# A change to a kernel

A Trainium2 kernel in raw Bass. Each change is traced through the code before it is run; then its result is given, and at the end why.

## The inputs

From the reference program:

~~~python
kernel_name = 'mk_vit_tower_cls_d1_tok_img256_r4_f965d7'
~~~

The reference program's inputs, by name, type and shape:

~~~text
x: float32 [32, 64, 64, 3]
cls_tok: float32 [1, 1, 64]
L0_tok_fc0_w: float32 [3, 32]
L0_tok_fc0_b: float32 [32]
L0_tok_sw0: float32 [32, 32, 20, 20]
L0_tok_cw0: float32 [32, 32]
L0_tok_cb0: float32 [32]
L0_tok_sw1: float32 [32, 32, 20, 20]
L0_tok_cw1: float32 [32, 32]
L0_tok_cb1: float32 [32]
L0_tok_sw2: float32 [32, 32, 20, 20]
L0_tok_cw2: float32 [32, 32]
L0_tok_cb2: float32 [32]
L0_tok_sw3: float32 [32, 32, 20, 20]
L0_tok_cw3: float32 [32, 32]
L0_tok_cb3: float32 [32]
L0_tok_fc1_w: float32 [32, 64]
L0_tok_fc1_b: float32 [64]
L0_tok_fc2_w: float32 [64, 1]
L0_tok_fc2_b: float32 [1]
L0_attn_w_qkv: float32 [64, 192]
L0_attn_b_qkv: float32 [192]
L0_attn_w_proj: float32 [64, 64]
L0_attn_b_proj: float32 [64]
L0_ffn_gate_w: float32 [64, 64]
L0_ffn_lattice_weights: float32 [64, 64, 64]
L0_ffn_out_w: float32 [64, 64]
L0_ffn_out_b: float32 [64]
L0_ffn_ln_g: float32 [64]
L0_ffn_ln_b: float32 [64]
~~~

## The kernel

This version passes the check below. Parts that the changes do not touch are left out, as marked.

~~~python
from contextlib import ExitStack
import concourse.bass as bass
from concourse import mybir
NIMG, GRID, CH, MODES, LAYERS = 32, 64, 32, 20, 4
FC = 64
RI = 2
B4 = 4
NG = 4
GIMG = B4 * NG
PASSES = NIMG // GIMG
PIX = GRID * GRID
BANK = 512
# ... lines 13 to 31 left out
TABLE = EH0 + 4 * Q
TOK = GRID + 1
HEADS, HD = 8, 8
EXPERTS, TOPK = 64, 6
RADIUS = 32
EH = EXPERTS // 2
EPS = 1e-5
NT = NIMG * TOK
BC = 4
NC = NIMG // BC
CT = BC * TOK
NZ = 5
ZT = NT // NZ
VH = HD + 1
LW = EXPERTS + 2
SENTINEL = -3.0e38
LB = 8
LK = NIMG // LB
PAIRS = EXPERTS // 2
PROJECT_AT = [(k + 2) * PAIRS + 8 + 2 * i for k in range(LK - 1) for i in range(LB // BC)]
ADD_AT = [n + 2 for n in PROJECT_AT]
CENTRE_AT = [(k + 2) * PAIRS + 14 for k in range(LK - 1)]
FINISH_AT = [(k + 2) * PAIRS + 20 for k in range(LK - 1)]
# ... lines 55 to 61 stand in the diff
CONST_LOADS = 8
F32, BF16 = mybir.dt.float32, mybir.dt.bfloat16
ALU = mybir.AluOpType
ACT = mybir.ActivationFunctionType
AX = mybir.AxisListType
class Count:
    def __init__(self, sem, per_turn, unit=1, credit=0):
        self.sem, self.stride, self.unit, self.credit = sem, per_turn * unit, unit, credit
class Steps:
    def __init__(self, eng):
        self.eng, self.turn = eng, 0
    def wait(self, count, done):
        value = self.turn * count.stride + done * count.unit + count.credit
# ... lines 75 to 78 left out
def vit_kernel(nc, coords_w, coords_c, expand0, fc0_t, tables, spec_w, fc1_w, fc1_b, fc2_w, fc2_b,
# ... lines 80 to 83 left out
    with ctx:
# ... lines 85 to 88 left out
        X = sb("X", [128, NG, B4, 4, 4, GRID])
# ... lines 90 to 108 left out
        ident = sb("ident", [128, 128])
        TABLES = sb("TABLES", [128, LAYERS, TABLE])
# ... lines 111 to 120 left out
        GATE, WO, OB = sb("GATE", [GRID, EXPERTS]), sb("WO", [128, GRID]), sb("OB", [TOK, GRID])
        LNG, LNB = sb("LNG", [TOK, GRID]), sb("LNB", [TOK, GRID])
        HM = sb("HM", [GRID, HEADS])
# ... lines 124 to 126 left out
        TR = work[:, 5120:10240].rearrange("p (r a b c) -> p r a b c", r=2, a=B4, b=MODES)
        PSALL = ctx.enter_context(nc.psum_tensor("PSALL", [128, 8, BANK], F32))
        PS = [PSALL[:, i, :] for i in range(8)]
# ... lines 130 to 150 left out
        ho_out = Count(sem("hidden_stored"), NG, unit=128)
        arena = X[:].rearrange("p g b q c w -> p (g b q c w)")
        H = arena[0:TOK, 0:2048].rearrange("p (b d) -> p b d", b=NIMG)
        Y = arena[0:TOK, 2048:6144].rearrange("p (b t d) -> p b t d", b=NIMG, t=2)
        TMP = arena[0:TOK, 6144:8192].rearrange("p (b d) -> p b d", b=NIMG)
        YT = arena[:, 8192:8192 + NT]
        QTW = arena[:, 10272:10272 + NT + 128]
        QT = QTW[0:GRID, 0:NT]
        KT = arena[0:GRID, 12352:12352 + NT]
        V = T1[0:TOK, 0].rearrange("p a b -> p (a b)")[:, 0:NIMG * HEADS * VH].rearrange("p (b h e) -> p b h e", b=NIMG, h=HEADS)
        VZ = T1[:, 0].rearrange("p a b -> p (a b)")
        O = T1[0:TOK, 1].rearrange("p a b -> p (a b)")[:, 0:2048].rearrange("p (b d) -> p b d", b=NIMG)
        modes_mem = TR.rearrange("p r a b c -> p (r a b c)")
        sw_mem = SW[:].rearrange("p a b c -> p (a b c)")
        KMZ = sw_mem[:, 8320:8320 + 2 * HEADS * CT].rearrange("p (r h t) -> p r h t", r=2, h=HEADS)
        KM = KMZ[0:GRID]
        HT = HEADS * TOK
        PR = sw_mem[0:TOK, 0:4 * HT].rearrange("p (r h t) -> p r h t", r=4, h=HEADS)
        PTZ = sw_mem[:, 4 * HT:6 * HT].rearrange("p (r h t) -> p r h t", r=2, h=HEADS)
# ... lines 170 to 180 stand in the diff
        PARTS3 = sw_mem[:, 0:NT].bitcast(BF16).rearrange("p (g t) -> p g t", g=2)
        REST = sw_mem[:, 6 * HT + 1024:6 * HT + 1024 + 2 * NT].rearrange("p (g t) -> p g t", g=2)
        WE = spec_mem[:, 0:EXPERTS // 2 * GRID].rearrange("p (e d) -> p e d", d=GRID)
        SEL = sw_mem[:, 6 * HT:6 * HT + 1024].bitcast(BF16).rearrange("p (e n) -> p e n", n=128)
        SQ = T1[0:TOK].rearrange("p s a b -> p (s a b)")[:, 0:NIMG * GRID].rearrange("p (b d) -> p b d", b=NIMG)
        M8 = spec_mem[0:TOK, 2560:2560 + NIMG * 8].rearrange("p (b e) -> p b e", b=NIMG)
        smx = sb("smx", [TOK, NIMG, HEADS])
        emx = sb("emx", [TOK, NIMG, HEADS])
        rden = sb("rden", [TOK, NIMG, HEADS])
        st = sb("st", [TOK, 4, NIMG])
        h_in, last_h_in, tail_w = sem("tokens_loaded"), sem("last_tokens_loaded"), sem("tail_weights_loaded")
        middle_h_in, wide_zeroed = sem("middle_tokens_loaded"), sem("qkv_rows_zeroed")
        hidden_tokens = hid_scr.rearrange("p g b (h w) -> h (p g b) w", w=GRID)
# ... lines 194 to 197 left out
        high_ready, rest_ready, mid_ready, lo_ready = sem("high_ready"), sem("rest_ready"), sem("middle_ready"), sem("low_ready")
# ... lines 199 to 204 left out
        chosen, weighed, ln_ready, scaled = sem("chosen"), sem("chosen_weighed"), sem("last_layernorm_ready"), sem("last_scaled")
# ... lines 206 to 209 left out
        km_ready, s_full, s_ready = sem("masked_keys_ready"), sem("scores_full"), sem("scores_ready")
# ... lines 211 to 216 left out
        le_ready, lx_ready, sc_ready = sem("shifted_logits_ready"), sem("exp_logits_ready"), sem("expert_scores_ready")
# ... lines 218 to 241 left out
        def tail_tensor(pe):
            pe.wait_ge(tail_w, 16 * TAIL_LOADS)
            pe.wait_ge(wide_zeroed, 1)
            def transposes(c, src, width, dst, full):
                for i in range(BC):
                    m = pe.transpose(dst[0:width, i * TOK:(i + 1) * TOK], src(c * BC + i), ident[0:TOK, 0:TOK])
# ... lines 248 to 264 left out
            def outside_sums(c):
# ... lines 266 to 268 left out
                pe.matmul(PS[5 + c % 2][0:TOK, 0:BC * GRID].rearrange("p (b h e) -> p b h e", b=BC, h=HEADS), OUTSIDE[:],
                          V[:, c * BC:(c + 1) * BC, :, 0:HD], start=True, stop=True).then_inc(nv_full, 1)
            for i in range(6):
                pe.matmul(PS[7], ident[:], TABLES[:, :, 0:128], start=True, stop=True)
            for c in range(NC + 2):
                if c < NC:
# ... lines 275 to 278 left out
                if 1 <= c <= NC:
# ... lines 280 to 282 left out
            def scores(b):
                if b == 0:
                    pe.wait_ge(q_ready, NC)
                    pe.wait_ge(k_ready, NC)
                    pe.wait_ge(v_ready, NC)
                    pe.wait_ge(yt_ready, NC)
                    pe.wait_ge(nv_ready, NC)
                    pe.wait_ge(ones_set, 1)
                if b % BC == 0:
                    pe.wait_ge(km_ready, HEADS * (b // BC + 1))
# ... lines 293 to 302 left out
            def turn_probs(b):
# ... lines 304 to 306 left out
                for h in range(HEADS):
                    m = pe.transpose(PTP[0:TOK, h // 4, h % 4 * TOK:(h % 4 + 1) * TOK], PR[:, b % 4, h, :],
                                     ident[0:TOK, 0:TOK])
                m.then_inc(pt_full, 1)
            def values(b):
# ... lines 312 to 314 left out
                for h in range(HEADS):
                    at, v = (b % BC * HEADS + h) * VH, (b * HEADS + h) * VH
                    m = pe.matmul(PS[6][0:TOK, at:at + HEADS * VH], PTZ[:, b % 2, h, :], VZ[:, v:v + HEADS * VH],
# ... lines 318 to 330 left out
            def gate_rows(c):
                if c == 0:
                    pe.wait_ge(pj_ready, (ROWS_AT - 5) // BC)
                elif c == 1:
                    pe.wait_ge(pj_ready, (ROWS_AT - 5) // BC + 1)
                elif c == 2:
                    pe.wait_ge(s_ready, NIMG)
                if c % 2 == 0:
                    pe.wait_ge(y_ready, LK + c * BC // LB + 1)
                if c:
                    pe.wait_ge(lg_ready, c)
                transposes(c, lambda b: Y[:, b].rearrange("p t d -> p (t d)"), 128, PS[7] if c < 2 else PS[0], gt_full)
            def gate_logits(c):
                pe.wait_ge(gt_ready, c + 1)
                for i in range(BC):
                    b = c * BC + i
                    m = pe.matmul((PS[7] if c < 2 else PS[1])[0:TOK, i * EXPERTS:(i + 1) * EXPERTS], YT[0:GRID, b * TOK:(b + 1) * TOK],
                                  GATE[:], start=True, stop=True)
                m.then_inc(lg_full, 1)
            def score_rows(c):
# ... lines 351 to 357 stand in the diff
                    b = c * BC + i
                    for g in range(2):
                        m = pe.transpose(PS[6 + g][0:3 * EH, i * TOK:(i + 1) * TOK],
                                         SC3[b // LB % 2][:, b % LB, g].rearrange("p t e -> p (t e)"), ident[0:TOK, 0:TOK])
                m.then_inc(st_full, 1)
            for i in range(TAIL_STEPS):
                if i < NIMG:
                    scores(i)
                if LAG <= i < NIMG + LAG:
                    turn_probs(i - LAG)
                if i >= LAG + 1 and i - LAG - 1 < NIMG:
                    values(i - LAG - 1)
                if LAG + 2 < i < NIMG + LAG + 3 and (i - LAG - 3) % BC == BC - 1:
                    project((i - LAG - 3) // BC)
                if LAG + 1 < i < NIMG + LAG + 2 and (i - LAG - 2) % BC == BC - 1:
# ... lines 373 to 386 stand in the diff
            pe.wait_ge(sel_ready, 3 * SELECTED + 1)
            pe.wait_ge(zeros_set, 2)
            def broadcast(n):
                z, ep = n // PAIRS, n % PAIRS
                if ep == 0:
                    pe.wait_ge(lo_ready, -(-(z + 1) * ZT // CT))
                if n >= 4 and n % 2 == 0:
                    pe.wait_ge(zx_ready, n // 2 - 1)
                m = pe.matmul(PS[n % 4][:, 0:ZT], SEL[:, ep % (EH // 2), :], PARTS3[:, 2 * ep // EH, z * ZT:(z + 1) * ZT],
                              start=True, stop=True)
                if n % 2:
                    m.then_inc(bc_full, 1)
            def expert_products(n):
# ... lines 400 to 407 left out
            def output_projection(c):
                pe.wait_ge(lt_ready, -(-(c + 1) * CT // ZT))
                if c == 0:
                    pe.wait_ge(rest_ready, NC)
                if c >= 2:
                    pe.wait_ge(f_ready, c - 1)
                for i in range(BC):
                    b = c * BC + i
                    m = pe.matmul(PS[6 + c % 2][0:TOK, i * GRID:(i + 1) * GRID], LT[:, b * TOK:(b + 1) * TOK], WO[:],
                                  start=True, stop=True)
                m.then_inc(f_full, 1)
            for n in range(0, NZ * PAIRS + 4, 2):
                if n in PROJECT_AT:
                    output_projection(PROJECT_AT.index(n))
                if n < NZ * PAIRS:
                    broadcast(n)
# ... lines 424 to 429 stand in the diff
            act.wait_ge(tail_w, 16 * TAIL_LOADS)
            def feature_rows(c, rows, done):
                act.wait_ge(yt_full, done + c + 1)
                nc.scalar.copy(YT[0:rows, c * CT:(c + 1) * CT], PS[c % 2][0:rows, 0:CT]).then_inc(yt_ready, 1)
            def deviation(n, k):
                a = slice(k * LB, (k + 1) * LB)
                act.wait_ge(var_ready, n * LK + k + 1)
                nc.scalar.activation(st[:, 2, a], st[:, 1, a], ACT.Sqrt).then_inc(dev_ready, 1)
            def mask_keys(c, heads):
                for h in heads:
                    nc.scalar.activation(KM[:, c % 2, h, :], KT[:, c * CT:(c + 1) * CT], ACT.Copy,
                                         scale=HM[:, h:h + 1]).then_inc(km_ready, 1)
            for k in range(LK - 1):
                deviation(0, k)
            feature_rows(0, GRID, 0)
            for c in range(NC):
# ... lines 446 to 450 left out
                if c + 1 < NC:
# ... lines 452 to 456 left out
                nc.scalar.activation(KT[:, c * CT:(c + 1) * CT], PS[3][0:GRID, 0:CT], ACT.Identity, bias=BQK[:, 1:2]
                                     ).then_inc(k_ready, 1)
                if c:
                    outside_sums_out(act, c - 1)
            outside_sums_out(act, NC - 1)
            act.wait_ge(k_ready, NC)
            def exp_logits(k):
                a = slice(k * LB, (k + 1) * LB)
                act.wait_ge(le_ready, k + 1)
                nc.scalar.activation(SC[:, a], SC[:, a], ACT.Exp).then_inc(lx_ready, 1)
            def gate_rows_out(c):
                act.wait_ge(gt_full, c + 1)
                nc.scalar.copy(YT[:, c * CT:(c + 1) * CT], (PS[7] if c < 2 else PS[0])[:, 0:CT]).then_inc(gt_ready, 1)
# ... lines 470 to 476 stand in the diff
                t = slice(c * CT, (c + 1) * CT)
                act.wait_ge(st_full, c + 1)
                nc.scalar.copy(PARTS3[0:3 * EH, :, t], PSALL[0:3 * EH, 6:8, 0:CT]).then_inc(high_ready, 1)
            def middle_part(c):
                t = slice(c * CT, (c + 1) * CT)
                act.wait_ge(rest_ready, c + 1)
                nc.scalar.copy(PARTS3[0:2 * EH, :, t], REST[0:2 * EH, :, t]).then_inc(mid_ready, 1)
            for i in range(TAIL_STEPS):
                if i < NIMG - BC:
                    c, r = i // BC, i % BC
                    if r == 0 and c:
                        act.wait_ge(s_full, c * BC)
# ... lines 489 to 491 left out
                    act.wait_ge(sub_ready, b + 1)
                    nc.scalar.activation(PR[:, b % 4], PR[:, b % 4], ACT.Exp).then_inc(exp_ready, 1)
                    if b % BC == BC - 1:
                        a = slice(b - BC + 1, b + 1)
                        nc.scalar.activation(emx[:, a], smx[:, a], ACT.Exp, scale=-1.0).then_inc(em_ready, 1)
                if i >= LAG and i - LAG < NIMG:
                    b = i - LAG
                    act.wait_ge(pt_full, b + 1)
                    if b >= 2:
                        act.wait_ge(o_full, b - 1)
                    nc.scalar.copy(PT[:, b % 2].rearrange("p (a h) t -> p a (h t)", a=2), PTP[0:TOK]).then_inc(pt_ready, 1)
                if LAG + 1 < i < NIMG + LAG + 2 and (i - LAG - 2) % BC == BC - 1:
# ... lines 504 to 522 stand in the diff
                nc.scalar.copy(LT[:, z * ZT:(z + 1) * ZT], PS[4 + z % 2][:, 0:ZT]).then_inc(lt_ready, 1)
            deviation(2, LK - 1)
        def outside_sums_out(act, c):
            act.wait_ge(nv_full, c + 1)
            nc.scalar.copy(NV[:, c * BC:(c + 1) * BC, :], PS[5 + c % 2][0:TOK, 0:BC * GRID].rearrange("p (b d) -> p b d", b=BC)
                           ).then_inc(nv_ready, 1)
        def turn_out(act, c):
            act.wait_ge(ot_full, c + 1)
            nc.scalar.copy(OT[:, c % 2, :], PS[7][0:GRID, 0:CT]).then_inc(ot_ready, 1)
        def tail_pool(pool):
            pool.wait_ge(tail_w, 16 * TAIL_LOADS)
            def square(n, k):
                a = slice(k * LB, (k + 1) * LB)
                pool.wait_ge(centred, n * LK + k + 1)
                nc.gpsimd.tensor_tensor(Y[:, a, 1, :] if n < 2 else SQ[:, a], TMP[:, a], TMP[:, a], ALU.mult).then_inc(squared, 1)
            pool.wait_ge(mix_full.sem, PASSES * LAYERS * mix_full.stride)
# ... lines 539 to 542 left out
            for g in range(2):
                nc.gpsimd.memset(PARTS3[3 * EH:128, g], 0.0).then_inc(zeros_set, 1)
                pool.wait_ge(zeros_set, g + 1)
            for k in range(LK):
                square(0, k)
            def residual_and_bias(k):
                a = slice(k * LB, (k + 1) * LB)
                nc.gpsimd.tensor_tensor(H[:, a], H[:, a], BP[:].unsqueeze(1).broadcast_to([TOK, LB, GRID]), ALU.add).then_inc(hb_ready, 1)
            def weigh_outside(c):
                a = slice(c * BC, (c + 1) * BC)
                pool.wait_ge(em_ready, c + 1)
                nc.gpsimd.tensor_tensor(NV[:, a].rearrange("p b (h e) -> p (b h) e", h=HEADS),
                                        NV[:, a].rearrange("p b (h e) -> p (b h) e", h=HEADS),
                                        emx[:, a].rearrange("p b h -> p (b h)").unsqueeze(2).broadcast_to([TOK, BC * HEADS, HD]),
                                        ALU.mult).then_inc(nw_ready, 1)
            def chosen_scores(k):
                a = slice(k * LB, (k + 1) * LB)
# ... lines 560 to 570 stand in the diff
            pool.wait_ge(nv_ready, NC)
            for i in range(TAIL_STEPS):
                if i < NIMG:
                    pool.wait_ge(max_ready, i + 1)
                    nc.gpsimd.tensor_tensor(PR[:, i % 4], PR[:, i % 4],
                                            smx[:, i, :].unsqueeze(2).broadcast_to([TOK, HEADS, TOK]),
                                            ALU.subtract).then_inc(sub_ready, 1)
                if i < 3 * SELECTED:
                    r, e = EH * (i // SELECTED), i % SELECTED * 8
                    pool.wait_ge(sub_ready, i + 1)
                    nc.gpsimd.tensor_copy(SEL[r:r + EH].rearrange("p a n -> p (a n)").rearrange("p (e n) -> p e n", e=EH)[:, e:e + 8],
                                          ident[r:r + EH, r + e:r + e + 8].unsqueeze(2).broadcast_to([EH, 8, GRID])
                                          ).then_inc(sel_ready, 1)
                    pool.wait_ge(sel_ready, i + 1)
                if i == 3 * SELECTED:
                    pool.wait_ge(sub_ready, i + 1)
                    nc.gpsimd.memset(SEL[3 * EH:128], 0.0).then_inc(sel_ready, 1)
                    pool.wait_ge(sel_ready, i + 1)
                if i < NIMG and i % LB == 5:
                    residual_and_bias(i // LB)
                if BC <= i <= NIMG and i % BC == min(1, NIMG - i):
# ... lines 592 to 602 stand in the diff
            nc.gpsimd.tensor_tensor(F, Y[:, :, 0, :], OB[:].unsqueeze(1).broadcast_to(whole), ALU.add).then_inc(ob_ready, 1)
            pool.wait_ge(hl_ready, 1)
            for k in range(LK):
                square(2, k)
                if k < LK - 1:
                    a = slice(k * LB, (k + 1) * LB)
                    pool.wait_ge(ln_ready, k + 1)
                    nc.gpsimd.tensor_tensor(TMP[:, a], TMP[:, a], LNG[:].unsqueeze(1).broadcast_to([TOK, LB, GRID]), ALU.mult
                                            ).then_inc(scaled, 1)
                    pool.wait_ge(scaled, k + 1)
                    nc.gpsimd.tensor_tensor(TMP[:, a], TMP[:, a], H[:, a], ALU.add).then_inc(out_ready, 1)
        def tail_vector(dve):
            steps = [0]
            def link(ins):
                steps[0] += 1
                ins.then_inc(dve_step, 1)
                dve.wait_ge(dve_step, steps[0])
            def over(x, n=LB):
                return x.unsqueeze(2).broadcast_to([TOK, n, GRID])
            def rows(x, n):
                return x.unsqueeze(1).broadcast_to([TOK, n, GRID])
            def centre(src, k):
                a = slice(k * LB, (k + 1) * LB)
                link(nc.vector.reduce_sum(st[:, 0, a], src[:, a], AX.X))
                link(nc.vector.tensor_scalar(st[:, 0, a], st[:, 0, a], 1.0 / GRID, None, ALU.mult))
                nc.vector.tensor_tensor(TMP[:, a], src[:, a], over(st[:, 0, a]), ALU.subtract).then_inc(centred, 1)
            def variances(squares, n, k):
                a = slice(k * LB, (k + 1) * LB)
                dve.wait_ge(squared, n * LK + k + 1)
                link(nc.vector.reduce_sum(st[:, 1, a], squares[:, a], AX.X))
                nc.vector.tensor_scalar(st[:, 1, a], st[:, 1, a], 1.0 / GRID, EPS, ALU.mult, ALU.add).then_inc(var_ready, 1)
            def deviations(n, k):
                a = slice(k * LB, (k + 1) * LB)
                dve.wait_ge(dev_ready, n * LK + k + 1)
                link(nc.vector.reciprocal(st[:, 3, a], st[:, 2, a]))
                return a
            def first_norm(k):
                a = deviations(0, k)
                nc.vector.tensor_tensor(Y[:, a, 0, :], TMP[:, a], over(st[:, 3, a]), ALU.mult).then_inc(y_ready, 1)
            def in_head(m):
                if m in (9, 10):
                    if m == 9:
                        dve.wait_ge(fc1_full.sem, fc1_full.stride + GIMG)
# ... lines 646 to 652 left out
            def tail():
# ... lines 654 to 658 left out
                for c in range(NC):
                    heads = lambda x: x.rearrange("p b (h e) -> p b h e", h=HEADS)
# ... lines 661 to 670 left out
                def attended(c):
                    a = slice(c * BC, (c + 1) * BC)
                    heads = lambda x: x.rearrange("p b (h e) -> p (b h) e", h=HEADS)
                    sums = PS[6][0:TOK, 0:BC * HEADS * VH].rearrange("p (n e) -> p n e", e=VH)
                    inverse = rden[:, a, :].rearrange("p b h -> p (b h)")
                    dve.wait_ge(o_full, (c + 1) * BC)
                    nc.vector.reciprocal(inverse.unsqueeze(2), sums[:, :, HD:VH])
                    dve.wait_ge(nw_ready, c + 1)
                    link(nc.vector.tensor_tensor(heads(O[:, a, :]), sums[:, :, 0:HD], heads(NV[:, a, :]), ALU.subtract))
                    nc.vector.tensor_tensor(heads(O[:, a, :]), heads(O[:, a, :]),
                                            inverse.unsqueeze(2).broadcast_to([TOK, BC * HEADS, HD]), ALU.mult).then_inc(o_ready, 1)
# ... lines 682 to 687 left out
                def choice(k, step):
                    a = slice(k * LB, (k + 1) * LB)
                    if step == 0:
                        dve.wait_ge(lg_ready, (k + 1) * LB // BC)
                        for b in range(k * LB, (k + 1) * LB):
                            m = nc.vector.max(M8[:, b, :], LG[:, b, 0:EXPERTS])
                        link(m)
                    if step == 1:
                        link(nc.vector.tensor_tensor(SC[:, a], LG[:, a, 0:EXPERTS],
                                                     M8[:, a, 0:1].broadcast_to([TOK, LB, EXPERTS]), ALU.subtract))
                        dve.sem_inc(le_ready, 1)
                        link(nc.vector.memset(M8[:, a, TOPK:8], SENTINEL))
                    if step in (2, 3):
                        for b in range(k * LB + (step - 2) * BC, k * LB + (step - 1) * BC):
                            m = nc.vector.match_replace(LR[:, b, :], M8[:, b, :], LG[:, b, :], -SENTINEL)
                        link(m)
                    if step == 4:
                        nc.vector.tensor_tensor(TMP[:, a], LR[:, a, 0:EXPERTS], LG[:, a, 0:EXPERTS], ALU.not_equal).then_inc(chosen, 1)
                    if step == 6:
# ... lines 707 to 729 stand in the diff
                            dve.wait_ge(pt_full, i - 3)
                        nc.vector.tensor_tensor(
                            PR[:, i % 4].rearrange("p (a h) t -> p a (h t)", a=2), SPR[i % 2][0:TOK],
                            BAND4[:].unsqueeze(1).broadcast_to([TOK, 2, 4 * TOK]), ALU.mult).then_inc(s_ready, 1)
                        dve.wait_ge(s_ready, i + 1)
                        nc.vector.reduce_max(smx[:, i, :], PR[:, i % 4], AX.X).then_inc(max_ready, 1)
                    if LAG + 1 <= i <= NIMG + LAG and (i - LAG - 1) % BC == BC - 1:
                        attended((i - LAG - 1) // BC)
                    if LAG + 2 < i < NIMG + LAG + 3 and (i - LAG - 3) % BC == BC - 1:
                        residual((i - LAG - 3) // BC)
                    if i >= LN_STEP:
                        k, step = (i - LN_STEP) // LB, (i - LN_STEP) % LB
                        a, past = slice(k * LB, (k + 1) * LB), slice((k - 1) * LB, k * LB)
                        if k < LK and step == 0:
                            dve.wait_ge(pj_ready, (k + 1) * LB // BC)
                            nc.vector.reduce_sum(st[:, 0, a], H[:, a], AX.X).then_inc(sum_ready, 1)
                        if k < LK and step == 1:
                            dve.wait_ge(sum_ready, k + 1)
                            nc.vector.tensor_scalar(st[:, 0, a], st[:, 0, a], 1.0 / GRID, None, ALU.mult).then_inc(mean_ready, 1)
                        if k < LK and step == 2:
                            dve.wait_ge(mean_ready, k + 1)
                            nc.vector.tensor_tensor(TMP[:, a], H[:, a], over(st[:, 0, a]), ALU.subtract).then_inc(centred, 1)
                        if k < LK and step == 5:
                            dve.wait_ge(squared, LK + k + 1)
                            nc.vector.reduce_sum(st[:, 1, a], Y[:, a, 1, :], AX.X).then_inc(square_sum_ready, 1)
                        if k < LK and step == 6:
                            dve.wait_ge(square_sum_ready, k + 1)
                            nc.vector.tensor_scalar(st[:, 1, a], st[:, 1, a], 1.0 / GRID, EPS, ALU.mult, ALU.add).then_inc(var_ready, 1)
                        if 0 < k <= LK and step == 0:
                            dve.wait_ge(dev_ready, LK + k)
                            nc.vector.reciprocal(st[:, 3, past], st[:, 2, past]).then_inc(inverse_ready, 1)
                        if 0 < k <= LK and step in (1, 2):
                            at = slice((k - 1) * LB + (step - 1) * BC, (k - 1) * LB + step * BC)
                            dve.wait_ge(inverse_ready, k)
# ... lines 764 to 775 stand in the diff
                        dve.wait_ge(ob_ready, 1)
                    dve.wait_ge(f_full, c + 1)
                    nc.vector.tensor_tensor(F[:, a, :], PS[6 + c % 2][0:TOK, 0:BC * GRID].rearrange("p (b d) -> p b d", b=BC),
                                            F[:, a, :], ALU.add).then_inc(f_ready, 1)
                def centre_last(k):
                    dve.wait_ge(f_ready, (k + 1) * LB // BC)
                    centre(F, k)
                def finish_last(k):
                    variances(SQ, 2, k)
                    a = deviations(2, k)
                    nc.vector.tensor_tensor(TMP[:, a], TMP[:, a], over(st[:, 3, a]), ALU.mult).then_inc(ln_ready, 1)
                for n in range(0, NZ * PAIRS, 2):
                    z = n // PAIRS
                    dve.wait_ge(bc_full, n // 2 + 1)
                    if n >= ZR:
                        dve.wait_ge(zx_used, (n - ZR) // 2 + 1)
# ... lines 792 to 797 stand in the diff
                        centre_last(CENTRE_AT.index(n))
                    if n in FINISH_AT:
                        finish_last(FINISH_AT.index(n))
                for c in range(len(ADD_AT), NC):
                    add_projection(c)
                centre_last(LK - 1)
                finish_last(LK - 1)
                a = slice(NIMG - LB, NIMG)
                dve.wait_ge(ln_ready, LK)
                link(nc.vector.tensor_tensor(TMP[:, a], TMP[:, a], rows(LNG[:], LB), ALU.mult))
                nc.vector.tensor_tensor(TMP[:, a], TMP[:, a], H[:, a], ALU.add).then_inc(last_ready, 1)
            return in_head, tail
        block = ctx.enter_context(nc.Block())
        @block.sync
        def _(sp):
# ... lines 813 to 816 left out
            for dst, src in [(DW, dft_w), (TABLES, tables)]:
                sp.dma_start(dst[:], src).then_inc(first_consts, 16)
            for dst, src in [(E0, expand0), (F0, fc0_t), (EW, idft_w), (ident, ident_in),
# ... lines 820 to 838 left out
            def layer(p, l):
                if l == 0 and p:
                    sp.wait_ge(ho_out.sem, p * ho_out.stride)
# ... lines 842 to 858 left out
            for p in range(PASSES):
                for l in range(LAYERS):
                    layer(p, l)
                    if l == LAYERS - 1 and p + 1 < PASSES:
# ... lines 863 to 865 left out
                    if l + 1 < LAYERS or p + 1 < PASSES:
                        load_pieces((l + 1) % LAYERS)
                for n in range(NG):
                    if p == PASSES - 1 and n == 1:
                        sp.wait_ge(ho_out.sem, ho_out.stride)
                        sp.dma_start(H[0:1], cls_rows).then_inc(h_in, 16)
                        sp.dma_start(H[1:TOK, 0:GIMG], hidden_tokens[:, 0:GIMG]).then_inc(h_in, 16)
                    if p == PASSES - 1 and n == NG - 1:
                        sp.wait_ge(ho_out.sem, ho_out.stride + 128 * n)
                        sp.dma_start(H[1:TOK, GIMG:NIMG - B4], hidden_tokens[:, GIMG:NIMG - B4]).then_inc(middle_h_in, 16)
                    passes.wait(fc2_ready, B4 * (n + 1))
                    for d in range(4):
                        for q in range(2):
                            sp.dma_start(
                                hid_scr[p, n].rearrange("b (j q d n) -> q d j b n", j=2, q=2, d=4)[q, d],
                                HO[Q * d:Q * d + 2, :, 256 * q:256 * q + 256]).then_inc(ho_out.sem, 16)
                passes.next()
            sp.wait_ge(ho_out.sem, PASSES * NG * 128)
            tail_sync(sp)
        @block.tensor
        def _(pe):
# ... lines 887 to 909 left out
            def dft_rows(l, bank, at, z):
                for kyg in range(KYG):
                    m = pe.matmul(bank[:, at + kyg * KOUT:at + kyg * KOUT + 128],
                                  z[:, 2 * kyg:2 * kyg + 2].rearrange("p y c v -> p (y c v)"), TABLES[:, l, DH0:DH0 + 128],
# ... lines 914 to 935 left out
            def first_pointwise():
                for i in range(OCT):
                    for p in range(4):
                        m = pe.matmul(PS[3][Q * p:Q * p + Q, i * CH:(i + 1) * CH], F0[:, i, :], TABLES[0:CH, 0, 0:CH],
# ... lines 940 to 980 left out
            def inverse_rows(l, n, y):
# ... lines 982 to 988 left out
                for a, b in ((0, 8), (8, MODES // 2)):
                    for z in range(2):
                        for x in range(2):
                            m = pe.matmul(PSALL[64 * z:64 * z + 64, 4 + 2 * x + a // 8, 0:(b - a) * 2 * CH],
                                          TABLES[64 * x:64 * x + 64, l, EH0 + 64 * z:EH0 + 64 * z + 64],
# ... lines 994 to 996 left out
            def pointwise(l, n, t):
                for half in range(2):
# ... lines 999 to 1002 left out
                    for z in range(2):
                        p, bank = 2 * z + half, PS[2 * half + z]
                        row = slice(Q * p, Q * p + Q)
                        for q in range(4):
# ... lines 1007 to 1011 left out
                            else:
                                pe.matmul(bank[col, :], TABLES[row, l, 0:CH],
# ... lines 1014 to 1042 left out
            def keep_busy(count):
                for i in range(count):
                    pe.matmul(spec_bank[0][:, :], ident[:], work[:, 0:BANK], start=True, stop=True)
            def layer(p, l):
# ... lines 1047 to 1053 left out
                for n in range(NG):
                    for t in range(SETS):
                        if n == NG - 1 and t and l < LAYERS - 1:
                            columns(0)
                        if n == NG - 1 and t and l == LAYERS - 1 and p + 1 < PASSES:
# ... lines 1059 to 1073 left out
            for p in range(PASSES):
# ... lines 1075 to 1081 left out
                for m0 in range(GIMG + 1):
                    if m0 < GIMG:
                        for d in range(4):
                            k = 2 * m0 + d // 2
                            if d == 0 and m0 == 0 and p + 1 < PASSES:
# ... lines 1087 to 1103 left out
                    if p + 1 < PASSES:
# ... lines 1105 to 1114 left out
        def _(act):
# ... lines 1116 to 1123 left out
            def mixed(p, l):
# ... lines 1125 to 1130 left out
                if l == 0 and p:
                    act.wait_ge(ho_out.sem, p * ho_out.stride)
                for x in range(2):
                    straight(act, KXD - 1, x)
            def activated(l, n, t, p):
                turn.wait(x_full, 4 * n + 2 * t + p + 1)
                nc.scalar.activation(
                    X[:, n].rearrange("p b (z d) c w -> p d z b (c w)", z=2)[:, p, :, :, 2 * t * GRID:2 * (t + 1) * GRID],
                    PSALL[:, 2 * p:2 * p + 2, :].rearrange("p z (b n) -> p z b n", b=B4),
                    ACT.Gelu, bias=TABLES[:, l, BIAS:BIAS + 1]).then_inc(x_ready.sem, 1)
# ... lines 1141 to 1156 left out
            for p in range(PASSES):
# ... lines 1158 to 1160 left out
                for m in range(GIMG):
# ... lines 1162 to 1169 left out
                    if p + 1 < PASSES:
# ... lines 1171 to 1177 left out
        def _(dve):
# ... lines 1179 to 1234 left out
            for p in range(PASSES):
# ... lines 1236 to 1241 left out
                if p + 1 < PASSES:
                    first_rows_onto_partitions()
                for m in range(GIMG):
                    if m % 4 == 0 and m:
                        passes.wait(ho_out, m // 4)
                    if m == 1 and p + 1 < PASSES:
                        first_weights()
                    if p == PASSES - 1:
# ... lines 1250 to 1253 left out
                if p + 1 < PASSES:
                    passes.wait(ho_out, NG)
# ... lines 1256 to 1270 left out
def constants():
# ... lines 1272 to 1300 left out
    return {
        "dft_w": dft_w.reshape(128, 2, 2 * Q).astype(f), "rows": rows,
        "head_mask": np.kron(np.eye(HEADS, dtype=f), np.ones((HD, 1), f)),
        "outside": 1 - band, "band4": np.tile(band * f(HD ** -0.5), (1, 4)),
        "idft_w": np.pad(idft_w.reshape(128, GRID), ((0, 0), (GRID, GRID))).astype(f), "ident": np.eye(128, dtype=f),
    }
def layout(inputs):
# ... lines 1308 to 1314 left out
    xc = xa.reshape(PASSES, GIMG, 4, 4, 4, SETS, 2, GRID)
    xa = xa.reshape(PASSES, NOCT, OCT, 4, 4, 4, 2, 2, 2, Q)
    d["coords_w"] = xa.transpose(0, 5, 9, 1, 8, 4, 6, 2, 3, 7).reshape(PASSES, 128, NOCT * 1024)
    d["coords_c"] = xc.transpose(0, 4, 3, 5, 2, 1, 6, 7).reshape(PASSES, 128, GIMG * 128)
# ... lines 1319 to 1349 left out
    d["w_expert"] = ffn["lattice_weights"].reshape(EXPERTS // 2, 128, GRID).transpose(1, 0, 2)
# ... lines 1351 to 1353 left out
INS = ["coords_w", "coords_c", "expand0", "fc0_t", "tables", "spec_w", "fc1_w", "fc1_b", "fc2_w", "fc2_b",
       "w_qkv", "b_qk", "b_v", "w_proj", "b_proj", "gate_w", "w_expert", "out_w", "out_b", "ln_g", "ln_b", "cls_rows",
       "head_mask", "outside", "band4", "dft_w", "idft_w", "ident"]
def program(nc, arrays):
    args = [nc.dram_tensor(f"in_{n}", arrays[n].shape, F32, kind="ExternalInput").ap() for n in INS]
    args.append(nc.dram_tensor("spec_scr", (NG, KXD, B4 * RI * B4, MODES * CH), F32).ap())
    args.append(nc.dram_tensor("hid_scr", (PASSES, NG, B4, PIX), F32).ap())
# ... lines 1361 to 1370 left out
~~~

## The check

Each version is built for the chip and then run in the instruction-level simulator with its race detector on. The run must end, and the outputs must be finite and agree with the reference within bounds. A version can fail by a data race, a semaphore race, a deadlock, NaN or inf, wrong values, a read of memory that it has not written, or a refusal by the build. The simulator fills memory that was never written with NaN and refuses most reads of bytes that still belong to an earlier tile.

## Change 1, to the kernel above

~~~diff
--- before.py
+++ after.py
@@ -55,7 +55,12 @@
 ZR = 6
 LN_STEP = 13
 ROWS_AT, CHOICE_AT, PARTS_AT = 26, 32, 40
-TAIL_STEPS = PARTS_AT + LB * (LK - 1) + 7
+TAIL_STEPS = 52
+CHOICE_PAIR = [None, 0, 10, 20]
+def rows_step(i):
+    if i < ROWS_AT + 6 * BC:
+        return (i - ROWS_AT) // BC if i >= ROWS_AT and (i - ROWS_AT) % BC == 0 else None
+    return 6 + (i - ROWS_AT - 22) // 2 if i in (ROWS_AT + 22, ROWS_AT + 24) else None
 SELECTED = EXPERTS // 16
 LAG = 3
 TAIL_LOADS = 13
@@ -170,11 +175,11 @@
         PT = PTZ[0:TOK]
         NV = TMP
         OT = MIXED[0:GRID, 0:2 * CT].rearrange("p (r t) -> p r t", r=2)
-        LG = modes_mem[0:TOK, NT:NT + NIMG * LW].rearrange("p (b e) -> p b e", b=NIMG)
+        LG = arena[0:TOK, 14272:14272 + NIMG * LW].rearrange("p (b e) -> p b e", b=NIMG)
         LR = MIXED[0:TOK, 640:640 + NIMG * LW].rearrange("p (b e) -> p b e", b=NIMG)
         SC = XC[0:TOK].rearrange("p b c w -> p (b c w)").rearrange("p (b e) -> p b e", b=NIMG)
         SC3 = [m.rearrange("p (b g t e) -> p b g t e", b=LB, g=2, t=3)
-               for m in (modes_mem[0:TOK, 0:LB * 6 * EH], arena[0:TOK, 14432:14432 + LB * 6 * EH])]
+               for m in (arena[0:TOK, 10272:10272 + LB * 6 * EH], arena[0:TOK, 12352:12352 + LB * 6 * EH])]
         F = SC
         ZX = modes_mem[:, NT:NT + ZR * ZT].rearrange("p (r t) -> p r t", r=ZR)
         LT = modes_mem[:, 0:NT]
@@ -351,7 +356,7 @@
                 if c == 0:
                     pe.wait_ge(o_ready, NC)
                     pe.wait_ge(pj_ready, NC)
-                pe.wait_ge(sc_ready, c * BC // LB + 1)
+                pe.wait_ge(sc_ready, 2 * (c * BC // LB + 1))
                 if c:
                     pe.wait_ge(rest_ready, c)
                 for i in range(BC):
@@ -373,14 +378,14 @@
                     if i > ROWS_AT:
                         pe.wait_ge(lg_ready, min((i - ROWS_AT) // BC + 1, 2))
                     turn_attended((i - LAG - 2) // BC)
-                c, step = (i - ROWS_AT) // BC, (i - ROWS_AT) % BC
-                if 0 <= c < NC and step == 0:
-                    gate_rows(c)
-                if 0 <= c < NC and step == 1:
-                    gate_logits(c)
-                k, step = (i - PARTS_AT) // LB, (i - PARTS_AT) % LB
-                if 0 <= k < LK and step in (0, 2):
-                    score_rows(k * LB // BC + step // 2)
+                if rows_step(i - 1) is not None:
+                    gate_logits(rows_step(i - 1))
+                if rows_step(i) is not None:
+                    gate_rows(rows_step(i))
+                if i in (PARTS_AT, PARTS_AT + 2):
+                    score_rows((i - PARTS_AT) // 2)
+                if PARTS_AT - 2 <= i < PARTS_AT - 2 + 8:
+                    pe.matmul(PS[2], ident[:], TABLES[:, :, 0:128], start=True, stop=True)
             pe.wait_ge(gt_ready, NC)
             pe.wait_ge(lg_ready, NC)
             pe.wait_ge(we_in, 16)
@@ -424,6 +429,9 @@
                     broadcast(n + 1)
                 if n >= 4:
                     expert_products(n - 4)
+                for k in range(1, LK):
+                    if n // 2 - CHOICE_PAIR[k] in (9, 11):
+                        score_rows(2 * k + (n // 2 - CHOICE_PAIR[k]) // 11)
             for c in range(len(PROJECT_AT), NC):
                 output_projection(c)
         def tail_scalar(act):
@@ -470,7 +478,7 @@
             def gate_logits_out(c):
                 act.wait_ge(lg_full, c + 1)
                 if c == 0:
-                    act.wait_ge(ho_out.sem, PASSES * ho_out.stride)
+                    act.wait_ge(km_ready, HEADS * NC)
                 nc.scalar.copy(LG[:, c * BC:(c + 1) * BC, 0:EXPERTS],
                                (PS[7] if c < 2 else PS[1])[0:TOK, 0:BC * EXPERTS].rearrange("p (b e) -> p b e", b=BC)).then_inc(lg_ready, 1)
             def high_part(c):
@@ -504,19 +512,25 @@
                     turn_out(act, (i - LAG - 2) // BC)
                 if LN_STEP + 7 <= i < LN_STEP + 7 + LK * LB and (i - LN_STEP - 7) % LB == 0:
                     deviation(1, (i - LN_STEP - 7) // LB)
-                c, step = (i - ROWS_AT) // BC, (i - ROWS_AT) % BC
-                if 0 <= c < NC and step == 0:
-                    gate_rows_out(c)
-                if 0 <= c < NC and step == 1:
-                    gate_logits_out(c)
-                if i >= CHOICE_AT + 2 and (i - CHOICE_AT - 2) % LB == 0 and (i - CHOICE_AT - 2) // LB < LK:
-                    exp_logits((i - CHOICE_AT - 2) // LB)
-                k, step = (i - PARTS_AT) // LB, (i - PARTS_AT) % LB
-                if 0 <= k < LK and step in (0, 2):
-                    high_part(k * LB // BC + step // 2)
-                if 0 <= k < LK and step in (3, 5):
-                    middle_part(k * LB // BC + step // 4)
+                if rows_step(i - 1) is not None:
+                    gate_logits_out(rows_step(i - 1))
+                if rows_step(i) is not None:
+                    gate_rows_out(rows_step(i))
+                if i == CHOICE_AT + 2:
+                    exp_logits(0)
+                if i in (PARTS_AT, PARTS_AT + 2):
+                    high_part((i - PARTS_AT) // 2)
+                if i in (PARTS_AT + 3, PARTS_AT + 5):
+                    middle_part((i - PARTS_AT) // 4)
+            exp_logits(1)
             for z in range(NZ):
+                if z < LK - 1:
+                    high_part(2 * z + 2)
+                    middle_part(2 * z + 2)
+                    high_part(2 * z + 3)
+                    if z + 2 < LK:
+                        exp_logits(z + 2)
+                    middle_part(2 * z + 3)
                 if z >= 2:
                     deviation(2, z - 2)
                 act.wait_ge(zx_used, (z + 1) * PAIRS // 2)
@@ -560,11 +574,11 @@
                 pool.wait_ge(chosen, k + 1)
                 pool.wait_ge(lx_ready, k + 1)
                 if k:
-                    pool.wait_ge(lo_ready, 2 * k - 1)
+                    pool.wait_ge(lo_ready, 2 * k)
                 nc.gpsimd.tensor_tensor(SC[:, a], SC[:, a], TMP[:, a], ALU.mult
                                         ).then_inc(weighed, 1)
             def low_part(c):
-                pool.wait_ge(weighed, min((c + 1) // 2 + 1, LK))
+                pool.wait_ge(weighed, c // 2 + 1)
                 t = slice(c * CT, (c + 1) * CT)
                 pool.wait_ge(mid_ready, c + 1)
                 nc.gpsimd.tensor_tensor(PARTS3[0:EH, :, t], REST[0:EH, :, t], PARTS3[0:EH, :, t], ALU.subtract).then_inc(lo_ready, 1)
@@ -592,11 +606,14 @@
                     weigh_outside(i // BC - 1)
                 if LN_STEP < i < LN_STEP + LK * LB and (i - LN_STEP - 3) % LB == 0:
                     square(1, (i - LN_STEP - 3) // LB)
-                if i >= CHOICE_AT + 5 and (i - CHOICE_AT - 5) % LB == 0 and (i - CHOICE_AT - 5) // LB < LK:
-                    chosen_scores((i - CHOICE_AT - 5) // LB)
-                k, step = (i - PARTS_AT) // LB, (i - PARTS_AT) % LB
-                if 0 <= k < LK and step in (4, 6):
-                    low_part(k * LB // BC + step // 6)
+                if i == CHOICE_AT + 5:
+                    chosen_scores(0)
+                if i in (PARTS_AT + 4, PARTS_AT + 6):
+                    low_part((i - PARTS_AT) // 6)
+            for k in range(1, LK):
+                chosen_scores(k)
+                low_part(2 * k)
+                low_part(2 * k + 1)
             pool.wait_ge(lo_ready, NC)
             whole = [TOK, NIMG, GRID]
             nc.gpsimd.tensor_tensor(H, H, LNB[:].unsqueeze(1).broadcast_to(whole), ALU.add).then_inc(hl_ready, 1)
@@ -707,23 +724,18 @@
                         dve.wait_ge(weighed, k + 1)
                         link(nc.vector.reduce_sum(st[:, 0, a], SC[:, a], AX.X))
                         link(nc.vector.reciprocal(st[:, 3, a], st[:, 0, a]))
-                    if step == 7:
+                    if step in (7, 8):
                         if k >= 2:
                             dve.wait_ge(st_full, LB // BC * (k - 1))
-                        for g in range(2):
-                            thrice = [TOK, LB, 3, EH]
-                            m = nc.vector.tensor_tensor(SC3[k % 2][:, :, g], SC[:, a, g * EH:(g + 1) * EH].unsqueeze(2).broadcast_to(thrice),
-                                                        st[:, 3, a].unsqueeze(2).unsqueeze(3).broadcast_to(thrice), ALU.mult)
-                        m.then_inc(sc_ready, 1)
+                        g, thrice = step - 7, [TOK, LB, 3, EH]
+                        nc.vector.tensor_tensor(SC3[k % 2][:, :, g], SC[:, a, g * EH:(g + 1) * EH].unsqueeze(2).broadcast_to(thrice),
+                                                st[:, 3, a].unsqueeze(2).unsqueeze(3).broadcast_to(thrice), ALU.mult).then_inc(sc_ready, 1)
                 def rest(c):
                     t = slice(c * CT, (c + 1) * CT)
                     dve.wait_ge(high_ready, c + 1)
                     nc.vector.tensor_tensor(REST[0:2 * EH, :, t], PSALL[0:2 * EH, 6:8, 0:CT], PARTS3[0:2 * EH, :, t], ALU.subtract
                                             ).then_inc(rest_ready, 1)
                 for i in range(TAIL_STEPS):
-                    if i == ROWS_AT:
-                        dve.wait_ge(ho_out.sem, PASSES * ho_out.stride)
-                        link(nc.vector.memset(LG[:, :, EXPERTS:LW], SENTINEL))
                     if i < NIMG:
                         dve.wait_ge(s_full, i + 1)
                         if i >= 4:
@@ -764,12 +776,13 @@
                             nc.vector.tensor_tensor(Y[:, at], TMP[:, at].unsqueeze(2).broadcast_to([TOK, BC, 2, GRID]),
                                                     st[:, 3, at].unsqueeze(2).unsqueeze(3).broadcast_to([TOK, BC, 2, GRID]), ALU.mult
                                                     ).then_inc(half_ready if step == 1 else y_ready, 1)
-                    k, step = (i - CHOICE_AT) // LB, (i - CHOICE_AT) % LB
-                    if 0 <= k < LK:
-                        choice(k, step)
-                    k, step = (i - PARTS_AT) // LB, (i - PARTS_AT) % LB
-                    if 0 <= k < LK and step in (2, 4):
-                        rest(k * LB // BC + step // 4)
+                    if i == CHOICE_AT - 1:
+                        dve.wait_ge(ho_out.sem, PASSES * ho_out.stride)
+                        link(nc.vector.memset(LG[:, :, EXPERTS:LW], SENTINEL))
+                    if CHOICE_AT <= i <= CHOICE_AT + 8:
+                        choice(0, i - CHOICE_AT)
+                    if i in (PARTS_AT + 2, PARTS_AT + 4):
+                        rest((i - PARTS_AT) // 4)
                 def add_projection(c):
                     a = slice(c * BC, (c + 1) * BC)
                     if c == 0:
@@ -792,6 +805,12 @@
                     nc.vector.tensor_tensor(ZX[:, n % ZR:n % ZR + 2, :], PSALL[:, n % 4:n % 4 + 2, 0:ZT],
                                             YT[:, z * ZT:(z + 1) * ZT].unsqueeze(1).broadcast_to([128, 2, ZT]), ALU.mult
                                             ).then_inc(zx_ready, 1)
+                    for k in range(1, LK):
+                        step = n // 2 - CHOICE_PAIR[k]
+                        if 0 <= step <= 8:
+                            choice(k, step)
+                        if step in (10, 12):
+                            rest(2 * k + step // 12)
                     if n in ADD_AT:
                         add_projection(ADD_AT.index(n))
                     if n in CENTRE_AT:
~~~

### Trace

1. The hunks in order.
 - Constants: `TAIL_STEPS` goes from 71 to 52; new `CHOICE_PAIR` and `rows_step(i)`.
 - Views: `LG` moves to arena 14272..16384; `SC3` moves to arena 10272..11808 and 12352..13888.
 - PE `score_rows`: `sc_ready` target doubles.
 - PE loop: gate rows and logits follow `rows_step`, `score_rows` 0 and 1 stay, and eight filler matmuls go into PS[2].
 - PE expert loop: `score_rows` 2..7 at pair steps.
 - ACT: `gate_logits_out(0)` waits on `km_ready` instead of `ho_out`; its loop follows `rows_step`; `exp_logits`, `high_part` and `middle_part` move partly after the loop.
 - Pool: `lo_ready` and `weighed` targets change; chosen and low parts for k >= 1 come after the loop.
 - DVE: step 7 of `choice` splits into 7 and 8; the `LG` memset moves to i = 31; `choice` and `rest` for k >= 1 move to the expert loop.

2. Sizes. TOK = 65, BC = 4, CT = 260, NC = 8, LB = 8, LK = 4, NT = 2080. The arena is 4*4*4*4*64 = 16384 columns. `LG` needs 32*66 = 2112, and 14272 + 2112 = 16384, an exact fit. Each `SC3` view needs 8*6*32 = 1536. `SC3[0]` ends at 11808, inside `QT` (10272..12352). `SC3[1]` ends at 13888, inside `KT` (12352..14432), below `LG`. No out-of-bounds access.

3. `rows_step` by hand. The first branch covers `i < ROWS_AT + 6 * BC` = 26 + 24 = 50.
 - i = 26, 30, 34, 38, 42, 46 give c = 0, 1, 2, 3, 4, 5.
 - i = 48 is below 50, so the first branch takes it: (48 - 26) % 4 = 22 % 4 = 2, and it returns None.
 - i = 50 goes to the second line, is ROWS_AT + 24, and gives 6 + (50 - 26 - 22)//2 = 7.
 The second line names `ROWS_AT + 22` = 48 for c = 6, but that value never reaches it. Does c = 6 get issued anywhere else? `gate_rows`, `gate_logits` and both ACT partners are called only through `rows_step(i)` and `rows_step(i - 1)` in the printed loops. It is never issued.

4. What follows on PE. At i = 47 `gate_logits(5)` runs (rows_step(46) = 5). At i = 48 and 49 nothing of the gate is issued. At i = 50 `gate_rows(7)` runs: `if c % 2 == 0` is false, then `if c: pe.wait_ge(lg_ready, c)` waits for 7. Who raises `lg_ready`? `gate_logits_out(c)` ends in `.then_inc(lg_ready, 1)`, once per call. Calls before this point are c = 0..5, six increments.

5. ACT at the same point. Its i = 50 turn calls `gate_rows_out(7)`, whose `act.wait_ge(gt_full, c + 1)` needs 8, while `gt_full` has been raised for c = 0..5 only, so it stands at 6. The seventh `lg_ready` could come only from `gate_logits_out(7)` at i = 51, behind this wait and behind its own `lg_full` >= 8. PE waits for 7 with 6 present; ACT waits for 8 with 6 present. Neither can move.

6. Would a different reading of the wait save it? With seven calls in all, `pe.wait_ge(gt_ready, NC)` and `pe.wait_ge(lg_ready, NC)` after the loop need 8 and could receive at most 7. `choice(3, 0)` needs `lg_ready` >= 8 as well. The stop does not hang on one wait only.

7. Can an earlier fault be met? `LG` overlaps `KT` at 14272..14432. `gate_logits_out(0)` waits `km_ready` >= 64, and `mask_keys` raises one per head and chunk, 8*8 = 64, so all ACT reads of `KT` are finished. The DVE memset at i = 31 follows `dve.wait_ge(s_full, i + 1)` = 32, and PE's `scores(28)` waited for `km_ready` 64. Closed by those two waits. ACT writes columns 0:64 of each image's row and the memset columns 64:66, disjoint. `choice(0)` reads after both: the memset is linked and `lg_ready` >= 2 is waited for.

8. `SC3[0]` over `QT`: first written at DVE i = 39, after all 32 scores were full (`s_full` 32). `score_rows(0)` at PE i = 40 needs `sc_ready` 2, raised at DVE i = 39 and 40 in `choice` steps 7 and 8. Both increments come from one engine and the wait asks for the total. DVE i = 38 needs `weighed` 1: Pool i = 37 needs `chosen` 1 (DVE i = 36) and `lx_ready` 1 (ACT i = 34, from `le_ready` at DVE i = 33). No cycle among these.

9. Filler in PS[2] at i = 38..45. The full definition of `SPR` is left out; two score buffers of two banks each fit banks 0..3. Before i = 38, PE's `gate_rows(2)` at i = 34 waited `s_ready` >= 32, after DVE's last score read. The operands are those of the earlier filler into PS[7], 512 columns, one bank. The bank of `project` is left out, but `score_rows(0)` and `gate_rows(0)` guard banks 6 and 7 with `pj_ready`, which suggests bank 7. Nothing printed puts another reader on PS[2] here.

10. Bank 7 traffic. `turn_attended` at i = 28 waits `lg_ready` 1 and at i = 32 waits 2. Logits 0 and 1 are issued at i = 27 and 31, before those turns, so no early stop. The swapped order, logits before rows, never meets both in one step, because row steps are at least four apart. `gate_rows(4)` at i = 42 needs `y_ready` 7, and DVE supplies it by i = 13 + 24 + 2 = 39. Closed.

11. ACT, Pool and DVE up to i = 49. `high_part` 0 and 1 (40, 42), `rest` 0 and 1 (42, 44), `middle_part` 0 and 1 (43, 45) and `low_part` 0 and 1 (44, 46) form a forward chain: `score_rows(1)` at i = 42 needs `rest_ready` 1, whose producer at DVE i = 42 needs `high_ready` 1 from ACT i = 40. It runs. The expert-phase parts for k >= 1 lie behind the stop: PE has not left the tail loop, so `bc_full` does not rise.

12. Weighing. The printed accesses up to i = 49 are ordered by named waits. The skipped c = 6 is arithmetic on constants and holds on every schedule: PE waits for `lg_ready` 7 with 6 increments, ACT for `gt_full` 8 with 6. The forecast is a hang at tail step 50, before any output of the last stages.

Verdict before the run: it deadlocks (chance of passing: 2 in 100).

### Result

The version deadlocked.

~~~text
DeadlockException: Deadlock detected!
simulate(): machine quiescent with 50 timeline(s) still parked — deadlock:
  core 0 I-11119: parked on SemWait { wait: SyncWait { sync_type: semaphore, id: 207, ant_name: Some("gate_rows_full"), wait_mode: sem_ge_imm, wait_value: Some(8), wait_reg: None }, receive_overhead_ns: 8 }
  core 0 I-12328: parked on SemWait { wait: SyncWait { sync_type: semaphore, id: 209, ant_name: Some("broadcast_full"), wait_mode: sem_ge_imm, wait_value: Some(1), wait_reg: None }, receive_overhead_ns: 7 }
[cut]
~~~

## Trying a fix

Steps 3 to 5 found it: `rows_step(48)` is None, so `gate_rows_full` stays at 6 below the 8 in the message, and `broadcast_full` stays below 1. The list is cut. A later wait ring also needs mending: `score_rows(7)` precedes the products that ACT awaits before `high_part(6)`.

~~~diff
--- before.py
+++ after.py
@@ -57,7 +57,7 @@
 ROWS_AT, CHOICE_AT, PARTS_AT = 26, 32, 40
 TAIL_STEPS = 52
-CHOICE_PAIR = [None, 0, 10, 20]
+CHOICE_PAIR = [None, 0, 10, 22]
 def rows_step(i):
-    if i < ROWS_AT + 6 * BC:
+    if i < ROWS_AT + 22:
         return (i - ROWS_AT) // BC if i >= ROWS_AT and (i - ROWS_AT) % BC == 0 else None
     return 6 + (i - ROWS_AT - 22) // 2 if i in (ROWS_AT + 22, ROWS_AT + 24) else None
~~~

Steps 46, 48 and 50 now give rows 5, 6 and 7. ACT's `zx_used` 32 needs `expert_products(62)` at n = 66; `score_rows(7)` moves from n = 62 to n = 66, behind it. `rest(7)` follows at n = 68, before the projection at n = 72 needs `rest_ready` 8. Left-out waits in `expert_products` and the moved views' races remain the risk. Chance of passing: 80 in 100.

The patched version passed the check.

The pass confirms that the two edits together end the stop; the patched version was not run on a chip. The bound restores chunk 6. The second ring stays unproven: its `zx_used` increment is in left-out lines, a guess that the text before and after the patch states flatly. The new value starts the choice for k = 3 at n = 44 instead of n = 40. Issuing the ACT parts for k = 3 before the z = 1 wait is another place to mend.

## Why change 1 failed

The rule comes from the code: a wait above every reachable increment never ends. Before the change, `(i - ROWS_AT) // BC` with step 0 gave every chunk one turn inside the longer tail loop.

The second ring, seen in no run, has its own rule: an engine must issue work before any wait that this work helps to release. At pair 20, PE's `score_rows(7)` at n = 62 waits for `rest_ready` 7, hence for `rest(6)` and `high_part(6)`, which ACT issues only after its z = 1 wait. That wait likely needs products issued at n = 66. Before the change these parts ran in the tail loop, ahead of every `zx_used` wait.

A chip would hang as well on the skipped chunk, since no instruction there supplies the missing counts.

The trace in hindsight. The forecast was right. Step 3 decided it, and steps 4 and 5 carried the counts to the printed wait. Step 9 rested on left-out lines for the banks of `SPR` and `project`. Step 11 set the k >= 1 parts aside as lying "behind the stop" and so left unexamined the order of `high_part(6)` and the `zx_used` wait; the patched version moves `score_rows(7)` behind the products that this wait likely needs. The first result settles that the tail loop stops at `gate_rows_out(7)`; the patched version keeps the filler matmuls and the moved buffers and passes.

To carry over. When a regular schedule is replaced by a piecewise step function, list every value it returns over the loop and check that each chunk appears once. When work moves into a later loop, check that each engine issues it before a wait which that work must help to release.
